# A change to a kernel

A Trainium2 kernel in raw Bass. Each change is traced through the code before it is run; then its result is given, and at the end why.

## The inputs

The reference program's inputs, by name, type and shape:

~~~text
x: float32 [2, 1024, 256]
ctx_1024: float32 [2, 77, 256]
fside_1x16xSxS2_0: float32 [1, 16, 1024, 77]
mask_Bx1x1xS2_ff0: float32 [2, 1, 1, 77]
L0_attn_Wq: float32 [256, 256]
L0_attn_Wk: float32 [256, 256]
L0_attn_Wv: float32 [256, 256]
L0_attn_Wff: float32 [256, 256]
L0_attn_bff: float32 [256]
L0_xattn_Wq: float32 [256, 1024]
L0_xattn_Wk: float32 [256, 1024]
L0_xattn_Wv: float32 [256, 1024]
L0_xattn_Wo: float32 [1024, 256]
L0_xattn_bo: float32 [256]
L0_ffn_ln_g: float32 [256]
L0_ffn_ln_b: float32 [256]
L0_ffn_attn_w: float32 [256, 256]
L0_ffn_attn_b: float32 [256]
L0_ffn_gate_w: float32 [256, 8]
L0_ffn_w1: float32 [8, 256, 1024]
L0_ffn_b1: float32 [8, 1024]
L0_ffn_w2: float32 [8, 1024, 256]
L0_ffn_b2: float32 [8, 256]
L0_ffn_next_w: float32 [256, 256]
L0_ffn_next_b: float32 [256]
L1_attn_adj_rows: int32 [32768]
L1_attn_adj_cols: int32 [32768]
L1_attn_adj_vals: float32 [32768]
L1_attn_wq: float32 [256, 64]
L1_attn_wk: float32 [256, 64]
L1_attn_wv_w: float32 [256, 256]
L1_attn_wv_b: float32 [256]
L1_attn_qkv_w: float32 [256, 1536]
L1_attn_out_w: float32 [512, 256]
L1_attn_out_b: float32 [256]
L1_attn_conv_w: float32 [8, 1, 33, 1]
L1_xattn_Wq: float32 [256, 1024]
L1_xattn_Wk: float32 [256, 1024]
L1_xattn_Wv: float32 [256, 1024]
L1_xattn_Wo: float32 [1024, 256]
L1_ffn_Wg: float32 [8, 256, 256]
L1_ffn_Wu: float32 [8, 256, 256]
L1_ffn_Wd: float32 [8, 256, 256]
L1_ffn_Wr: float32 [256, 8]
L1_ffn_temperature: float32 [1]
~~~

## The kernel

This version passes the check below. Parts that the changes do not touch are left out, as marked.

~~~python
import math
from contextlib import ExitStack
import numpy as np
import concourse.bass as bass
from concourse import mybir
F32 = mybir.dt.float32
F32R = mybir.dt.float32r
BF16 = mybir.dt.bfloat16
I32 = mybir.dt.int32
ALU = mybir.AluOpType
ACT = mybir.ActivationFunctionType
AX = mybir.AxisListType.X
class Signal:
    def __init__(self, sem, raised=0):
        self.sem, self.raised, self.base, self.step = sem, raised, raised, 1
    def up(self):
        self.raised += self.step
        return self.sem, self.step
    def take(self, step):
        self.base, self.step = self.raised, step
# ... lines 21 to 27 left out
    def wait_ge(self, signal, n):
        self.wait_value(signal, signal.base + n * signal.step)
# ... lines 30 to 33 left out
    def step(self, ins, signal=None):
        signal = signal or self.order
        ins.then_inc(*signal.up())
        self.wait_ge(signal, signal.count)
# ... lines 38 to 45 left out
        orders = [self.lasting() for _ in range(5)]
        self.pe, self.dve, self.act, self.pool, self.sp = [
            Engine(e, o) for e, o in zip((nc.tensor, nc.vector, nc.scalar, nc.gpsimd, nc.sync), orders)]
        self.orders = orders
        self.ends, self.stages, self.begin = [], 0, self.lasting()
    def lasting(self, step=1):
        return self.idle.pop(0).take(step)
    def semaphore_for(self, step=1):
# ... lines 54 to 56 left out
    def signals(self, n, step=1):
        return [self.semaphore_for(step) for _ in range(n)]
    def landing(self):
        return self.semaphore_for(16)
# ... lines 61 to 81 left out
    def sb(self, c, name, shape, dt=F32):
        self.places[name] = self.nc.sbuf_base
        return c.enter_context(self.nc.sbuf_tensor(name, shape, dt))
    def over(self, name, first, skip, shape, dt=F32R):
        return self.nc.alloc_sbuf_tensor_at(name, shape, dt, offset=self.places[first] + skip)
def mm(pe, o, l, r, first=True, last=True):
    return pe.e.matmul(o, l, r, start=first, stop=last, skip_group_check=True)
def tt(v, o, a, b, op):
    return v.e.tensor_tensor(o, a, b, op)
def ts(v, o, a, s1, s2, op0, op1):
    if op1 is None:
        return v.e.tensor_scalar(o, a, s1, None, op0)
    return v.e.tensor_scalar(o, a, s1, s2, op0, op1)
def sst(v, o, a, s, b, op0, op1):
    return v.e.scalar_tensor_tensor(out=o, in0=a, scalar=s, in1=b, op0=op0, op1=op1)
# ... lines 97 to 100 left out
def dma(q, o, i):
    return q.e.dma_start(raw(o), raw(i))
# ... lines 103 to 112 left out
        self.K = K
        nc, sb = K.nc, K.sb
# ... lines 115 to 169 left out
        ins = ts(v, self.PL[:, 2:3], self.PL[:, 0:1], 64.0, None, ALU.is_lt, None)
# ... lines 171 to 175 left out
        ins = ts(v, self.PL[:, 2:3], self.PL[:, 2:3], 2.0 ** 100, None, ALU.mult, None)
# ... lines 177 to 194 left out
        ins = ts(v, self.GP[:, 1:2], self.PL[:, 0:1], -log4, 95 * log4, ALU.mult, ALU.add)
# ... lines 196 to 258 left out
    def send(self, g, n=1, lots=4):
        for _ in range(n):
            k = self.sent
            if k < 256 and k // 64 < lots:
                self.sent += 1
                g.wait_ge(self.ready_dve, k // 64 + 1)
                g.wait_ge(self.zero_out, 17)
                if k:
                    g.wait_ge(self.added[(k - 1) % 2], (k - 1) // 2 + 1)
                g.e.indirect_dma_start(self.adj, bass.IndirectOffsetOnAxis(ap=self.IXE[:, k:k + 1], axis=0),
                                       self.EE[:, k:k + 1], None,
                                       compute_op=ALU.add).then_inc(*self.added[k % 2].up())
def transposed(K, pe, src, k, bk, done):
    pe.e.transpose(K.bank(bk)[:, 0:128], src[:, k, 0:128], K.ident[:, :])
    pe.e.transpose(K.bank(bk)[:, 128:256], src[:, k, 128:256], K.ident[:, :]).then_inc(*done.up())
def halves(ap):
    return ap.rearrange("p (c n) -> p c n", c=2)
# ... lines 276 to 287 left out
    SA = K.SA
    for i in range(16):
        before(i)
        ins = v.e.bn_stats(SA[:, i, 0:6], K.X[:, i, :])
    v.step(ins)
    for i in range(16):
        ins = v.e.bn_aggr(SA[:, i, 6:8], SA[:, i, 0:6])
# ... lines 295 to 300 left out
def standard(K, v, i, dst):
    return v.e.tensor_scalar(dst, K.X[:, i, :], K.SA[:, i, 6:7], K.SA[:, i, 8:9], ALU.subtract, ALU.mult)
def stage_a(K, block):
    A, X, XT, ident, bank = K.A, K.X, K.XT, K.ident, K.bank
    pe, v, s, g, sp = K.pe, K.dve, K.act, K.pool, K.sp
    c = ExitStack()
    sb = K.sb
# ... lines 308 to 340 left out
    xt_pe, xt_act, prep_pe, prep_act, prep_dve, prepv_pe, prepv_act = K.signals(7)
    smax_pe, smax_dve, mrow_dve, mrow_pe, mt_act, st_pe, st_act, pv_pe = K.signals(8)
    cx_in, ct_pe, ct_act = K.landing(), K.semaphore_for(), K.semaphore_for()
    ou_act, sel_pe, rb_dve, rq_dve, out_pe, out_dve, var_dve, sd_act, norm_done, xn_pe, xn_act = K.signals(11)
# ... lines 345 to 395 left out
        step = 4
# ... lines 397 to 464 left out
        elif job[0] in ("st", "xt", "prep", "prep_v", "turn", "ctx", "m") or job[0] == "sums":
# ... lines 466 to 479 left out
        free = {}
# ... lines 481 to 484 left out
        for _ in range(16):
# ... lines 486 to 680 left out
        S, parts = ((QS, (0, 1, 0)), (KS, (2, 2, 3)))[part % 2]
# ... lines 682 to 687 left out
        cols = slice(512 * half, 512 * half + 512)
# ... lines 689 to 769 left out
        g.step(g.e.affine_select(out=ident[:, :], in_=ident[:, :], compare_op=ALU.not_equal, fill=1.0, base=0,
                                 pattern=[[-1, 128]], channel_multiplier=1), ident_pool)
# ... lines 772 to 778 left out
        g.step(g.e.affine_select(out=sel[:, :].rearrange("p (a b) -> p a b", a=4),
                                 in_=sel[:, :].rearrange("p (a b) -> p a b", a=4),
                                 compare_op=ALU.not_equal, fill=1.0, base=-16, pattern=[[-32, 4], [0, 32]],
                                 channel_multiplier=1), sel_pool)
# ... lines 783 to 881 left out
    def __init__(self, K, WQ, WK, WV=None, WO=None):
# ... lines 883 to 892 left out
def stage_ctx(K, block, pre, scale, W, gate=None):
    A, X, XT, CT, bank = K.A, K.X, K.XT, K.CT, K.bank
    pe, v, s, g, sp = K.pe, K.dve, K.act, K.pool, K.sp
# ... lines 896 to 898 left out
    def sb(c, name, shape, area=None):
        if first:
            return K.sb(c, name, shape)
        area = area or ROOM
        size = 4 * math.prod(shape[1:])
        area[1] += -(-size // 32) * 32
        return K.over(name, area[0], area[1] - -(-size // 32) * 32, shape, F32)
# ... lines 906 to 933 left out
    kp_pe, kp_copy, vp_pe, vp_act, wt_pe, wt_dve, wt_act, m_pe, m_dve, m_act = K.signals(10)
    u_pe, u_dve, u_act, s_pe, sub_dve, max_dve, exp_act, p_dve, turn_pe, turn_act = K.signals(10)
    wo_pe, y_dve, yb_dve, bm_pool, xt_pe, xt_act, xl_dve, var_dve, sd_act = K.signals(9)
# ... lines 937 to 1036 left out
        free = {}
# ... lines 1038 to 1387 left out
class Shares:
    def __init__(self, K):
        W = K.over("c_WS", "LS", 0, [128, 2, 2, 2, 128])
        self.WS = [[W[:, w, part, :, :] for part in range(2)] for w in range(2)]
        self.W0, self.act, self.dve = K.W0, K.lasting(), K.lasting()
        self.XT = K.XT
# ... lines 1394 to 1406 left out
    def coarse_x(self, s, k, h):
        cols = slice(512 * h, 512 * h + 512)
        s.e.copy(self.XV[0][:, k, cols], self.XT[:, k, cols]).then_inc(*self.x_act.up())
    def fine_x(self, v, k, h):
        cols = slice(512 * h, 512 * h + 512)
        v.wait_ge(self.x_act, 2 * k + h + 1)
        tt(v, self.XV[1][:, k, cols], self.XT[:, k, cols], self.XV[0][:, k, cols].bitcast(F32), ALU.subtract).then_inc(*self.x_dve.up())
def stage_c(K, block):
    A, X, XT, ident, bank = K.A, K.X, K.XT, K.ident, K.bank
    pe, v, s, g, sp = K.pe, K.dve, K.act, K.pool, K.sp
    E = K.edges
    c = ExitStack()
    sb = K.sb
# ... lines 1420 to 1440 left out
    XH = [K.coarse[:, k, :] for k in range(2)]
# ... lines 1442 to 1454 left out
    wo_pe, wo_dve, var_dve, sd_act, norm_done, stat_dve, xt_pe, xt_act = K.signals(8)
    W = 32
# ... lines 1457 to 1584 left out
    ROOTS = (slice(0, 8), *(slice(t, t + 1) for t in range(8, 16)))
    def turn_bank(t):
        return 7 if t < 8 else 6 + t % 2
# ... lines 1588 to 1596 left out
    def tensor(_):
        K.behind(pe)
        free = {}
# ... lines 1600 to 1602 left out
        def product(w, P, bk, src):
# ... lines 1604 to 1609 left out
            parts = [(W, part, k) for k in range(2) for W, part in (
# ... lines 1611 to 1614 left out
        for job in jobs:
            kind, *a = job
            if kind == "prep_k":
                P, half = a
# ... lines 1619 to 1633 left out
            elif kind == "s":
                w, j = a
                P = w // 2
# ... lines 1637 to 1652 left out
            elif kind == "st":
                w, kt = a
                P, t = w // 2, 8 * w + kt
                bk = 2 + 2 * (t % 2)
                cols = slice(kt * 128, kt * 128 + 128)
# ... lines 1658 to 1701 left out
            elif kind in ("prep_v", "prep_w"):
# ... lines 1703 to 1706 left out
                cols = slice(512 * h, 512 * h + 512)
# ... lines 1708 to 1712 left out
                else:
# ... lines 1714 to 1716 left out
                    parts = [(x[:, k, tile], W, k) for k in range(2) for x, W in (
# ... lines 1718 to 1743 left out
    def vector(_):
        K.behind(v)
        for job in jobs:
            kind, *a = job
            if kind == "fine":
                P, w = a
                K.shares.fine(v, P, w)
            elif kind == "split_v":
                h, = a
                cols = slice(512 * h, 512 * h + 512)
                v.wait_ge(wvh_act, h + 1)
                tt(v, WVS[1][:, :, cols], W0.WV[:, :, cols], WVS[0][:, :, cols].bitcast(F32), ALU.subtract).then_inc(*wvl_dve.up())
            elif kind == "prep_k":
                P, half = a
                cols = slice(half * 512, half * 512 + 512)
# ... lines 1759 to 1823 left out
            elif kind == "norm":
# ... lines 1825 to 1828 left out
                v.e.bn_aggr(K.SA[:, t, 6:8], K.SA[:, t, 0:6]).then_inc(*stat_dve.up())
    def scalar(_):
        K.behind(s)
        for job in jobs:
            kind, *a = job
            if kind == "coarse":
                P, w = a
                if P and w:
                    s.wait_ge(k_pe, 2 * P)
                elif P:
                    s.wait_ge(q_pe, 2 * P)
# ... lines 1840 to 1842 left out
            elif kind == "split_v":
                h, = a
                cols = slice(512 * h, 512 * h + 512)
                s.e.copy(WVS[0][:, :, cols], W0.WV[:, :, cols]).then_inc(*wvh_act.up())
            elif kind == "prep_k":
                P, half = a
                cols = slice(half * 512, half * 512 + 512)
                s.wait_ge(k_pe, nth[job])
                if P > 1:
                    s.wait_ge(st_pe, 16 * (P - 1))
                s.e.copy(KH[P % 2][:, cols], bank(prep_bank(P, True))).then_inc(*kh_act.up())
# ... lines 1854 to 1884 left out
            elif kind == "turn_x":
# ... lines 1886 to 1891 left out
                s.e.copy(halves(K.LS[:, kt % 4, :]), halves(bank(x_bank(b, kt))[:, 0:256])).then_inc(*xv_act.up())
# ... lines 1893 to 1898 left out
            elif kind == "root":
                r, = a
                s.wait_ge(var_dve, r + 1)
                s.e.activation(K.SA[:, ROOTS[r], 9], K.SA[:, ROOTS[r], 7], ACT.Sqrt,
                               bias=K.epsc[:, 0:1]).then_inc(*sd_act.up())
            elif kind == "turn":
                t, = a
                s.wait_ge(xt_pe, t + 1)
                s.e.copy(XT[:, :, t * 128:t * 128 + 128], halves(bank(turn_bank(t))[:, 0:256])).then_inc(*xt_act.up())
# ... lines 1908 to 1933 left out
    def sync(_):
        K.behind(sp)
        for job in jobs:
# ... lines 1937 to 1973 left out
            elif kind == "recip":
# ... lines 1975 to 1980 left out
                for h in range(2):
                    dma(sp, RB[w % 2][64 * h:64 * h + 64, :],
                        rdram[64 * h:64 * h + 64, :].rearrange("p k -> (p k)").rearrange("(o n) -> o n", o=1).broadcast_to(
# ... lines 1984 to 1986 left out
def row(K, name, n=256):
    return K.A[name].rearrange("(o d) -> o d", o=1).broadcast_to([128, n])
class Consts:
    def __init__(self, K):
        self.CR = K.over("f_CR", "LS", 0, [84, 128], F32)
        self.AW = K.over("f_AW", "LS", 512, [128, 2, 256], F32)
        self.cr_in, self.aw_in = K.lasting(16), K.lasting(16)
    def load(self, sp, A):
        for place, name in ((slice(0, 64), "L0_ffn_b1"), (slice(64, 80), "L0_ffn_b2")):
            dma(sp, self.CR[place, :], A[name].rearrange("e (f p) -> (e f) p", p=128)).then_inc(*self.cr_in.up())
        for place, name in ((slice(80, 82), "L0_ffn_ln_g"), (slice(82, 84), "L0_ffn_ln_b")):
            dma(sp, self.CR[place, :], A[name].rearrange("(f p) -> f p", p=128)).then_inc(*self.cr_in.up())
        dma(sp, self.AW[:, :, :], A["L0_ffn_attn_w"].rearrange("(c p) n -> p c n", p=128)).then_inc(*self.aw_in.up())
def stage_f(K, block):
    A, X, XT, bank = K.A, K.X, K.XT, K.bank
# ... lines 2002 to 2017 stand in the diff
    rows_in, nw_in, ahead_in = [K.landing() for _ in range(3)]
# ... lines 2019 to 2055 stand in the diff
                yield "wt", w, j
        for n in range(12, 16):
            yield "xt", n
        for j in range(2):
# ... lines 2060 to 2066 stand in the diff
        pe.e.transpose(bank(0)[:, 0:84], CR[:, :], K.ident[0:84, 0:84]).then_inc(*cc_pe.up())
        for job in jobs:
            kind, *a = job
# ... lines 2070 to 2133 stand in the diff
            elif kind == "wt":
# ... lines 2135 to 2143 stand in the diff
                        ins = pe.e.transpose(bank(K.ahead.wt_bank(w, j))[:, 256 * q + 128 * k:256 * q + 128 * k + 128],
                                             K.ahead.WA[:, k, 512 * w + 128 * p:512 * w + 128 * p + 128], K.ident[:, :])
                ins.then_inc(*wt_pe.up())
    def vector(_):
        K.behind(v)
# ... lines 2149 to 2155 stand in the diff
        v.step(v.e.reciprocal(SA[:, :, 8], SA[:, :, 9]))
        for i in range(3):
            norm(i)
        v.wait_ge(cc_pe, 1)
        v.e.tensor_copy(CC[:, :], bank(0)[:, 0:84]).then_inc(*cc_dve.up())
        norm(3)
        for job in jobs:
            kind, *a = job
            if kind == "a":
                t, = a
# ... lines 2166 to 2188 stand in the diff
                if r:
# ... lines 2190 to 2221 stand in the diff
        v.wait_ge(wt_pe, 2)
        v.e.tensor_copy(*K.ahead.turned(1, 0)).then_inc(*K.ahead.wt_dve.up())
        v.wait_ge(xt_act, 16)
        for m in range(2):
            ins = landmarks(m, 6, 8)
        ins.then_inc(*xl_dve.up())
        v.wait_ge(wt_pe, 4)
        v.e.tensor_copy(*K.ahead.turned(1, 1)).then_inc(*K.ahead.wt_dve.up())
    def landmarks(m, first, last):
        a, b = 8 * m + first, 8 * m + last
        return v.e.tensor_reduce(K.ahead.XL[:, :, 8 * a:8 * b],
                                 XT[:, :, 128 * a:128 * b].rearrange("p c (m l) -> p c m l", l=16), AX, ALU.add)
    def scalar(_):
        K.behind(s)
        s.e.activation(SA[:, :, 9], SA[:, :, 7], ACT.Sqrt, bias=K.epsc[:, 0:1]).then_inc(*sd_act.up())
        s.wait_ge(cc_dve, 1)
        for job in jobs:
            kind, *a = job
            if kind == "turn":
# ... lines 2241 to 2265 stand in the diff
                s.wait_ge(var_dve, r + 1)
                s.e.activation(by_half[:, :, es, 9], by_half[:, :, es, 7], ACT.Sqrt, bias=K.epsc[:, 0:1]).then_inc(*root_act.up())
            elif kind == "xt":
                n, = a
                i = tiles[n]
                s.wait_ge(xt_pe, n + 1)
                s.e.copy(XT[:, :, i * 128:i * 128 + 128], halves(bank(xt_bank(n))[:, 0:256])).then_inc(*xt_act.up())
            elif kind == "wt_copy":
                w, j = a
                s.wait_ge(wt_pe, 2 * j + w + 1)
# ... lines 2276 to 2292 stand in the diff
            if e == 3:
                K.ahead.load(sp, A, ahead_in)
    K.run(block, tensor, vector, scalar, gpsimd, sync)
    c.close()
class Ahead:
    def __init__(self, K, c, WO):
        sb = K.sb
# ... lines 2300 to 2303 left out
        self.TT = sb(c, "d_TT", [128, 8, 160])
        self.VBB = sb(c, "d_VBB", [128, 256])
        self.OBB = sb(c, "d_OBB", [128, 256])
        self.XL = sb(c, "d_XL", [128, 2, 128])
        self.WT = [WO[:, 4 * w:4 * w + 4, :] for w in range(2)]
# ... lines 2309 to 2315 stand in the diff
    def load(self, sp, A, landed):
        for name, W in (("L1_attn_qkv_w", self.WA[:, :, :]), ("L1_attn_wv_w", self.WVW[:, :, :]),
                        ("L1_attn_out_w", self.WOUT[:, :, :]), ("L1_attn_wq", self.WQK[:, :, 0:64]),
                        ("L1_attn_wk", self.WQK[:, :, 64:128])):
            dma(sp, W, A[name].rearrange("(c p) n -> p c n", p=128)).then_inc(*landed.up())
        dma(sp, self.TT[:, :, :], A["conv_toeplitz"]).then_inc(*landed.up())
        dma(sp, self.VBB[:, :], row(self.K, "L1_attn_wv_b")).then_inc(*landed.up())
        dma(sp, self.OBB[:, :], row(self.K, "L1_attn_out_b")).then_inc(*landed.up())
def stage_d(K, block, W1, tiles):
    A, X, XT, bank = K.A, K.X, K.XT, K.bank
    pe, v, s, g, sp = K.pe, K.dve, K.act, K.pool, K.sp
    adj = K.edges.adj
    H = K.ahead
# ... lines 2329 to 2331 left out
    sb = K.sb
    VV = sb(c, "d_VV", [128, 8, 512])
    EN = sb(c, "d_EN", [128, 16, 256])
# ... lines 2335 to 2343 left out
    M = {n: sb(c2, "d_" + n, [128, 4, 64]) for n in ("AT", "z", "zT", "xzT", "t", "I4", "W3", "W2")}
# ... lines 2345 to 2353 left out
    WQ, WK, WV, WO = tiles
# ... lines 2355 to 2358 left out
    WT, wt_act, wt_dve = H.WT, H.wt_act, H.wt_dve
# ... lines 2360 to 2362 left out
    a2_pe, a2s_dve, a2e_act, a2_dve, col_pe, rm_dve, rmt_pe, inv_dve, sc_pe, sc_dve, at_pe, at_dve, z0_dve = K.signals(13)
# ... lines 2364 to 2367 left out
    o_pe, o_act, o_dve, e_pe, eb_dve, en_dve, en_pool, et_pe, et_act = K.signals(9)
# ... lines 2369 to 2394 left out
    def schedule():
# ... lines 2396 to 2432 left out
        for half in range(2):
            for p in range(4):
                yield "o", half, p
# ... lines 2436 to 2454 left out
        elif job[0] in ("e", "et", "qk", "adj"):
            place[job] = {"e": 0, "et": 2, "qk": 4, "adj": 6}[job[0]] + job[1] % 2
    def low(i):
        return bank(i)[:, 0:256].rearrange("p (a n) -> p a n", n=64)
    def high(i):
# ... lines 2460 to 2466 stand in the diff
        def product(o, left, right, done):
            for p in range(4):
                for h in range(2):
                    rows = slice(64 * h, 64 * h + 64)
                    ins = mm(pe, o[rows, p, :], left[rows, p, :], right[rows, p, :])
            ins.then_inc(*done.up())
        for job in jobs:
# ... lines 2474 to 2484 left out
            elif kind == "a2":
                pe.wait_ge(l_act, 2)
                for bp in range(8):
                    b, p = divmod(bp, 4)
                    for h in range(2):
                        rows = slice(64 * h, 64 * h + 64)
# ... lines 2491 to 2493 left out
            elif kind == "v":
                i, = a
                for k in range(2):
                    ins = mm(pe, bank(bk), XT[:, k, 128 * i:128 * i + 128], WA[:, k, 1024:1536], k == 0, k == 1)
                ins.then_inc(*v_pe.up())
                free[bk] = [(v_act, i + 1)]
            elif kind == "m":
                w, k = a
                pe.wait_ge(wt_dve if w else wt_act, 2)
# ... lines 2503 to 2515 left out
            elif kind == "rm":
# ... lines 2517 to 2519 left out
                pe.e.transpose(bank(2)[0:1, 128:256], RM[:, 1:2], K.ident[:, :]).then_inc(*rmt_pe.up())
# ... lines 2521 to 2617 left out
            elif kind == "o":
                half, p = a
# ... lines 2620 to 2633 left out
                ins.then_inc(*o_pe.up())
                free[bk] = [(o_dve if p % 2 else o_act, nth[job] // 2 if p % 2 else (nth[job] + 1) // 2)]
            elif kind == "e":
# ... lines 2637 to 2640 left out
                pe.wait_ge(o_dve, 2 * (i // 4 + 1))
# ... lines 2642 to 2674 left out
    def vector(_):
# ... lines 2676 to 2682 left out
        for job in jobs:
# ... lines 2684 to 2780 left out
                v.e.tensor_copy(M["W2"][:, :, :], low(2)).then_inc(*w2_dve.up())
            elif kind == "o":
                half, p = a
# ... lines 2784 to 2817 left out
    def scalar(_):
        K.behind(s)
        for job in jobs:
# ... lines 2821 to 2867 left out
            elif kind == "o":
                half, p = a
# ... lines 2870 to 2914 left out
class Gate:
    def __init__(self, K, EN, VB, al):
        self.K, self.EN, self.VB, self.al, self.SG = K, EN, VB, al, K.LS
        self.NM = K.stt[:, 0, 0:4]
    def signals(self):
        K = self.K
        self.sig_act, self.sq_act, self.dif_dve, self.mul_dve, self.mul_pool, self.mix_dve, self.mix_stat = K.signals(7)
        self.sd_act, self.rs_dve, self.x_act, self.x_dve, self.xt_pe, self.xt_act = K.signals(6)
    def mixed(self, engine, i):
        engine.wait_ge(self.mul_pool if i % 2 else self.mul_dve, i // 2 + 1)
    def vector(self, n):
        v, EN, X, SA, al = self.K.dve, self.EN, self.K.X, self.K.SA, self.al
# ... lines 2927 to 2945 left out
    ROOTS = (slice(0, 4), slice(4, 16))
    def roots_dve(self, r):
        v, SA = self.K.dve, self.K.SA
        tiles = self.ROOTS[r]
# ... lines 2950 to 2964 left out
    def roots_act(self, r):
        s, SA = self.K.act, self.K.SA
        tiles = self.ROOTS[r]
# ... lines 2968 to 2970 left out
        s, X = self.K.act, self.K.X
# ... lines 2972 to 2991 left out
class Experts:
    def __init__(self, K, tiles):
        WQ, WK, WV, WO = [t[:, :, :].rearrange("p a n -> p (a n)") for t in tiles]
# ... lines 2995 to 3014 left out
def stage_h(K, block, out):
    A, X, XT, SA, bank = K.A, K.X, K.XT, K.SA, K.bank
    pe, v, s, g, sp = K.pe, K.dve, K.act, K.pool, K.sp
    Q = K.experts
    c = ExitStack()
    sb = K.sb
    WH = sb(c, "h_WH", [128, 8, 3, 2, 256], F32R)
    WL = sb(c, "h_WL", [128, 8, 3, 2, 256], F32R)
    XH = [sb(c, f"h_XH{i}", [128, 2, 512], F32R) for i in range(2)]
    XLo = [sb(c, f"h_XL{i}", [128, 2, 512], F32R) for i in range(2)]
    HH = [sb(c, f"h_HH{i}", [128, 2, 512], F32R) for i in range(2)]
    HL = [sb(c, f"h_HL{i}", [128, 2, 512], F32R) for i in range(2)]
# ... lines 3027 to 3035 left out
    up_pe, silu_act, pr_dve, hh_act, hl_dve, down_pe, acc_dve = K.signals(7)
    var_dve, sd_act, nm_dve, x_dve, x_act = K.signals(5)
# ... lines 3038 to 3074 left out
    def tensor(_):
        K.behind(pe)
        for job in jobs:
# ... lines 3078 to 3080 left out
            elif kind == "up":
                n, = a
                tb, e = divmod(n, 8)
                for i in range(2):
                    for w in range(2):
# ... lines 3086 to 3090 left out
                        parts = [(W, x, k) for k in range(2) for W, x in ((WH, XH), (WL, XH), (WH, XLo))]
# ... lines 3092 to 3094 left out
            elif kind == "down":
# ... lines 3096 to 3099 left out
                for i in range(4):
# ... lines 3101 to 3104 left out
                    parts = [(h, W, k) for k in range(2) for h, W in ((HH, WH), (HH, WL), (HL, WH))]
# ... lines 3106 to 3254 left out
        g.step(g.e.affine_select(out=LT[:, :, :], in_=LT[:, :, :], compare_op=ALU.is_ge, fill=1.0, base=0, pattern=[[-1, 8], [1, 8]],
                          channel_multiplier=0), lt_pool)
# ... lines 3257 to 3270 left out
def build(nc, A, out):
    with ExitStack() as ctx:
        K = Kernel(nc, ctx, A)
        PS = ctx.enter_context(nc.psum_tensor("PS", [128, 4096], F32))
        K.bank = lambda i, n=1: PS[:, 512 * i:512 * (i + n)]
        K.X = K.sb(ctx, "X", [128, 16, 256])
        K.XT = K.sb(ctx, "XT", [128, 2, 2048])
        K.ident = K.sb(ctx, "ident", [128, 128])
        K.epsc = K.sb(ctx, "epsc", [128, 1])
        K.onesf = K.sb(ctx, "onesf", [128, 128])
        K.ZB = K.sb(ctx, "ZB", [128, 256])
        K.stt = K.sb(ctx, "stt", [128, 4, 16])
        K.LS = K.sb(ctx, "LS", [128, 4, 256])
        K.SA = K.sb(ctx, "SA", [128, 16, 10])
        K.CT = K.sb(ctx, "CT", [128, 2, 154])
        K.EE = K.sb(ctx, "e_EE", [128, 256])
        K.IXE = K.sb(ctx, "e_IX", [128, 256], I32)
        parts = ExitStack()
        K.HL = [K.sb(parts, f"a_{n}", [128, 1024], F32R) for n in ("QH", "QL", "KH", "KL")]
        QH, QL, KH, KL = [t[:, :].bitcast(F32) for t in K.HL]
        K.W0 = Weights(K, (QH, QL), (KH, KL))
        ectx = ExitStack()
        K.edges = Edges(K, ectx)
        with nc.Block() as block:
# ... lines 3295 to 3309 left out
            WQ, WK, WV = [K.sb(last, "g_" + n, [128, 2, 1024]) for n in ("WQ", "WK", "WV")]
# ... lines 3311 to 3354 left out
~~~

## The check

Each version is built for the chip and then run in the instruction-level simulator with its race detector on. The run must end, and the outputs must be finite and agree with the reference within bounds. A version can fail by a data race, a semaphore race, a deadlock, NaN or inf, wrong values, a read of memory that it has not written, or a refusal by the build. The simulator fills memory that was never written with NaN and refuses most reads of bytes that still belong to an earlier tile.

## Change 1, to the kernel above

~~~diff
--- before.py
+++ after.py
@@ -2002,16 +2002,27 @@
     pe, v, s, g, sp = K.pe, K.dve, K.act, K.pool, K.sp
     c = ExitStack()
     sb = K.sb
-    GT = sb(c, "f_GT", [128, 2, 2048])
-    NW = sb(c, "f_NW", [128, 2, 256])
+    GH = [sb(c, f"f_GH{i}", [128, 2, 2, 128], F32R) for i in range(3)]
+    GL = [sb(c, f"f_GL{i}", [128, 2, 2, 128], F32R) for i in range(3)]
     AB = sb(c, "f_AB", [128, 256])
     NBB = sb(c, "f_NB", [128, 256])
     W1 = [sb(c, f"f_W1{i}", [128, 2, 1024]) for i in range(2)]
     W2 = [sb(c, f"f_W2{i}", [128, 8, 256]) for i in range(2)]
-    HT = [sb(c, f"f_HT{i}", [128, 8, 256]) for i in range(2)]
-    YT = [sb(c, f"f_YT{i}", [128, 2, 256]) for i in range(2)]
+    W1L = [K.over(f"f_W1L{i}", f"f_W1{i}", 0, [128, 2, 1024]) for i in range(2)]
+    W2L = [K.over(f"f_W2L{i}", f"f_W2{i}", 0, [128, 8, 256]) for i in range(2)]
+    W1H = [K.over(f"f_W1H{i}", "a_QH", 8192 * i, [128, 2, 1024]) for i in range(2)]
+    W2H = [K.over(f"f_W2H{i}", "a_QH", 16384 + 8192 * i, [128, 8, 256]) for i in range(2)]
+    NW = sb(c, "f_NW", [128, 2, 256])
+    NWL = K.over("f_NWL", "f_NW", 0, [128, 2, 256])
+    NWH = sb(c, "f_NWH", [128, 2, 256], F32R)
+    HT = [sb(c, f"f_HT{i}", [128, 2, 256]) for i in range(4)]
+    HTL = [K.over(f"f_HTL{i}", f"f_HT{i}", 0, [128, 2, 256]) for i in range(4)]
+    HTH = [sb(c, f"f_HTH{i}", [128, 2, 256], F32R) for i in range(4)]
+    YTH = [sb(c, f"f_YTH{i}", [128, 2, 256], F32R) for i in range(2)]
+    YTL = [sb(c, f"f_YTL{i}", [128, 2, 256], F32R) for i in range(2)]
     TN = sb(c, "f_TN", [128, 4, 256])
     TM = sb(c, "f_TM", [128, 4, 256])
+    FM = sb(c, "f_FM", [128, 4, 256])
     CC = sb(c, "f_CC", [128, 84])
     CR, AW = K.consts.CR, K.consts.AW
     cr_in, aw_in = K.consts.cr_in, K.consts.aw_in
@@ -2019,37 +2030,50 @@
     w1_in = [K.landing() for _ in range(2)]
     w2_in = [K.landing() for _ in range(2)]
     cc_pe, cc_dve, sd_act, n_dve, nt_pe, nt_act = K.signals(6)
-    a_pe, a_dve, at_dve, gt_pe, gt_act = K.signals(5)
-    h_pe, h_act, y_pe, y_dve, o_pe, o_dve, gelu_act, sum_dve = K.signals(8)
+    a_pe, a_dve, at_dve, gt_pe, gt_act, gl_dve = K.signals(6)
+    w1h_act, w1l_dve, w2h_act, w2l_dve, nwh_act, nwl_dve = K.signals(6)
+    h_pe, h_act, hh_act, hl_dve, y_pe, yh_act, yl_dve, o_pe, o_dve, gelu_act, sum_dve = K.signals(11)
     var_dve, root_act, x_dve, xt_pe, xt_act, xl_dve, wt_pe = K.signals(7)
-    gt_pair = [GT[:, k, :].rearrange("p (m t) -> p m t", m=2) for k in range(2)]
     SA = K.SA
     by_half = SA[:, :, :].rearrange("p (m e) n -> p m e n", m=2)
+    x_pair = X[:, :, :].rearrange("p (m e) d -> p m e d", m=2)
     tiles = [e + 8 * m for e in range(8) for m in range(2)]
     LATE = (slice(0, 6), slice(6, 8))
     def schedule():
-        for i in range(20):
-            if i < 16:
-                yield "turn", i
-            if 2 <= i < 18:
-                yield "a", i - 2
-            if i >= 4:
-                yield "turn_g", i - 4
-        for e in range(8):
-            n = 0
-            for f in range(8):
-                yield "h", e, f
-                if e == 7:
-                    yield "xt", f
-            for d in range(2):
-                yield "y", e, d
-                if e == 7:
-                    yield "xt", 8 + 2 * d
-                    yield "xt", 9 + 2 * d
-            if e == 6:
+        for kind, i in (("turn", 0), ("turn", 1), ("turn", 2), ("a", 0), ("turn", 3), ("a", 1), ("turn_g", 0), ("a", 2),
+                        ("turn_g", 1), ("a", 3), ("turn_g", 2), ("turn_g", 3)):
+            yield kind, i
+            if kind == "turn_g" and i in (1, 3):
+                yield "split1", 0, i // 2
+        for P in range(34):
+            e, p = divmod(P, 4)
+            if P == 1:
+                yield "split_n",
+            if P < 32:
+                yield "h", P
+                if e < 6:
+                    i = 2 * e + 4
+                    for kind, n in ((("turn", i),), (("a", i), ("turn", i + 1)), (("turn_g", i), ("a", i + 1)),
+                                    (("turn_g", i + 1),))[p]:
+                        yield kind, n
+                if p < 2:
+                    yield "split2", e, p
+                elif e < 7:
+                    yield "split1", e + 1, p - 2
+            if P == 32:
+                yield "marks", 0
+            if P >= 2:
+                yield "y", P - 2
+            if P == 33:
+                yield "marks", 1
+            if p == 2 and e:
+                yield "o", e - 1
+            if P == 26:
                 yield "root", 0
-            for m in range(2):
-                yield "o", e, m
+            if 29 <= P < 33:
+                for n in range(3):
+                    yield "xt", 3 * (P - 29) + n
+        yield "o", 7
         yield "root", 1
         for j in range(2):
             for w in range(2):
@@ -2060,7 +2084,17 @@
             yield "wt_copy", 0, j
     jobs = list(schedule())
     def xt_bank(n):
-        return 7 if n < 12 else (7, 0, 1, 2)[n - 12]
+        return (0, 1, 2, 6)[n - 12] if n > 11 else 5 + n % 2
+    def turn_bank(i):
+        return 5 if i > 3 else (0, 1, 2, 7)[i]
+    def a_bank(i):
+        return 6 if i > 3 else (4, 5, 6, 3)[i]
+    def back_bank(i):
+        return 5 if i > 3 else (0, 1, 4, 7)[i]
+    def cols(i):
+        return slice(128 * tiles[i], 128 * tiles[i] + 128)
+    def gated(G, i):
+        return G[i // 2 % 3][:, :, i % 2, :]
     def tensor(_):
         K.behind(pe)
         pe.wait_ge(cr_in, 4)
@@ -2070,64 +2104,78 @@
             if kind == "turn":
                 i, = a
                 pe.wait_ge(n_dve, i + 1)
-                if i > 1:
-                    pe.wait_ge(nt_act, 2 * (i - 1))
-                transposed(K, pe, TN, i % 4, 2 + i % 2, nt_pe)
+                if i > 4 and i % 2:
+                    pe.wait_ge(nt_act, 2 * i)
+                elif i > 4:
+                    pe.wait_ge(gl_dve, i)
+                transposed(K, pe, TN, i % 4, turn_bank(i), nt_pe)
             elif kind == "a":
                 t, = a
-                bk = 4 + t % 2
                 pe.wait_ge(nt_act, 2 * (t + 1))
                 pe.wait_ge(aw_in, 1)
-                if t > 1:
-                    pe.wait_ge(a_dve, t - 1)
-                mm(pe, bank(bk)[:, 0:256], XT[:, 0, 128 * t:128 * t + 128], AW[:, 0, :], True, False)
-                mm(pe, bank(bk)[:, 0:256], XT[:, 1, 128 * t:128 * t + 128], AW[:, 1, :], False, True).then_inc(*a_pe.up())
+                if t > 4:
+                    pe.wait_ge(a_dve, t)
+                o = bank(a_bank(t))[:, 0:256]
+                mm(pe, o, XT[:, 0, cols(t)], AW[:, 0, :], True, False)
+                mm(pe, o, XT[:, 1, cols(t)], AW[:, 1, :], False, True).then_inc(*a_pe.up())
             elif kind == "turn_g":
                 t, = a
                 pe.wait_ge(at_dve, t + 1)
-                if t > 1:
-                    pe.wait_ge(gt_act, t - 1)
-                transposed(K, pe, TM, t % 4, 6 + t % 2, gt_pe)
+                if t > 3 and t % 2:
+                    pe.wait_ge(gl_dve, t)
+                elif t > 3:
+                    pe.wait_ge(nt_act, 2 * (t + 2))
+                transposed(K, pe, FM, t % 4, back_bank(t), gt_pe)
             elif kind == "h":
-                e, f = a
-                bk = f % 3
-                n = 8 * e + f
-                pe.wait_ge(w1_in[e % 2], e // 2 + 1)
-                pe.wait_ge(gt_act, 16)
+                P, = a
+                e, p = divmod(P, 4)
+                pe.wait_ge(w1l_dve, 2 * e + p // 2 + 1)
+                pe.wait_ge(gl_dve, 2 * e + 2)
                 pe.wait_ge(cc_dve, 1)
-                if f > 2:
-                    pe.wait_ge(h_act, n - 2)
-                elif e:
-                    pe.wait_ge(h_act, 8 * (e - 1) + (6 + f if f < 2 else 5) + 1)
-                for k in range(2):
-                    ins = mm(pe, bank(bk)[:, 0:256].rearrange("p (m t) -> p m t", m=2), W1[e % 2][:, k, 128 * f:128 * f + 128],
-                             gt_pair[k][:, :, 128 * e:128 * e + 128], k == 0, k == 1)
-                ins.then_inc(*h_pe.up())
+                for f in (2 * p, 2 * p + 1):
+                    n = 8 * e + f
+                    if n > 2:
+                        pe.wait_ge(h_act, n - 2)
+                    parts = [(W, G, k) for k in range(2) for W, G in ((W1H, GH), (W1L, GH), (W1H, GL))]
+                    for q, (W, G, k) in enumerate(parts):
+                        ins = mm(pe, bank(n % 3)[:, 0:256], W[e % 2][:, k, 128 * f:128 * f + 128],
+                                 G[e % 3][:, k, :, :].rearrange("p m t -> p (m t)"), q == 0, q == 5)
+                    ins.then_inc(*h_pe.up())
             elif kind == "y":
-                e, d = a
-                pe.wait_ge(w2_in[e % 2], e // 2 + 1)
-                if e:
-                    pe.wait_ge(y_dve, 2 * e - 1 + d)
-                for f in range(8):
-                    pe.wait_ge(h_act, 8 * e + f + 1)
-                    ins = mm(pe, bank(3 + d)[:, 0:256], W2[e % 2][:, f, 128 * d:128 * d + 128], HT[e % 2][:, f, :], f == 0, f == 7)
+                P, = a
+                e, p = divmod(P, 4)
+                pe.wait_ge(w2l_dve, 2 * e + p // 2 + 1)
+                pe.wait_ge(hl_dve, P + 1)
+                if e > 1:
+                    pe.wait_ge(yl_dve, 2 * (e - 1))
+                for d in range(2):
+                    parts = [(W, h, j) for j in range(2) for W, h in ((W2H, HTH), (W2L, HTH), (W2H, HTL))]
+                    for q, (W, h, j) in enumerate(parts):
+                        ins = mm(pe, bank(3 + e % 2)[:, 256 * d:256 * d + 256], W[e % 2][:, 2 * p + j, 128 * d:128 * d + 128],
+                                 h[P % 4][:, j, :], p == 0 and q == 0, p == 3 and q == 5)
                 ins.then_inc(*y_pe.up())
             elif kind == "o":
-                e, m = a
-                pe.wait_ge(y_dve, 2 * (e + 1))
-                pe.wait_ge(nw_in, 1)
+                e, = a
+                pe.wait_ge(yl_dve, 2 * (e + 1))
+                pe.wait_ge(nwl_dve, 1)
                 if e:
-                    pe.wait_ge(o_dve, 2 * e - 1 + m)
-                for k in range(2):
-                    ins = mm(pe, bank(5 + m)[:, 0:256], YT[e % 2][:, k, 128 * m:128 * m + 128], NW[:, k, :], k == 0, k == 1)
+                    pe.wait_ge(o_dve, e)
+                for m in range(2):
+                    parts = [(y, N, k) for k in range(2) for y, N in ((YTH, NWH), (YTH, NWL), (YTL, NWH))]
+                    for q, (y, N, k) in enumerate(parts):
+                        ins = mm(pe, bank(7)[:, 256 * m:256 * m + 256], y[e % 2][:, k, 128 * m:128 * m + 128], N[:, k, :],
+                                 q == 0, q == 5)
                 ins.then_inc(*o_pe.up())
             elif kind == "xt":
                 n, = a
                 pe.wait_ge(x_dve, n + 1)
-                if n < 13:
-                    pe.wait_ge(gt_act, 16)
-                    if n:
-                        pe.wait_ge(xt_act, n)
+                if 1 < n < 12:
+                    pe.wait_ge(xt_act, n - 1)
+                elif n < 2:
+                    pe.wait_ge(gl_dve, 16)
+                    pe.wait_ge(a_dve, 16)
+                elif n == 15:
+                    pe.wait_ge(xt_act, 12)
                 else:
                     pe.wait_ge(h_act, 64)
                 transposed(K, pe, X, tiles[n], xt_bank(n), xt_pe)
@@ -2135,9 +2183,10 @@
                 w, j = a
                 pe.wait_ge(ahead_in, 8)
                 if j:
-                    pe.wait_ge(o_dve, 15 + w)
+                    pe.wait_ge(xt_act, 12)
+                    pe.wait_ge(o_dve, 8)
                 else:
-                    pe.wait_ge(y_dve, 15 + w)
+                    pe.wait_ge(yl_dve, 16)
                 for q in range(2):
                     for k in range(2):
                         p = 2 * j + q
@@ -2149,7 +2198,7 @@
         def norm(i):
             if i > 3:
                 v.wait_ge(nt_pe, i - 3)
-            standard(K, v, i, TN[:, i % 4, :]).then_inc(*n_dve.up())
+            standard(K, v, tiles[i], TN[:, i % 4, :]).then_inc(*n_dve.up())
         def normed(n):
             standard(K, v, tiles[n], X[:, tiles[n], :]).then_inc(*x_dve.up())
         v.wait_ge(sd_act, 1)
@@ -2166,23 +2215,52 @@
                 v.wait_ge(a_pe, t + 1)
                 if t > 3:
                     v.wait_ge(gt_pe, t - 3)
-                tt(v, TM[:, t % 4, :], bank(4 + t % 2)[:, 0:256], X[:, t, :], ALU.add).then_inc(*a_dve.up())
-                v.wait_ge(a_dve, t + 1)
-                v.wait_ge(rows_in, 2)
-                tt(v, TM[:, t % 4, :], TM[:, t % 4, :], AB[:, :], ALU.add).then_inc(*at_dve.up())
+                tt(v, FM[:, t % 4, :], bank(a_bank(t))[:, 0:256], X[:, tiles[t], :], ALU.add).then_inc(*a_dve.up())
                 if t + 4 < 16:
                     norm(t + 4)
+                v.wait_ge(a_dve, t + 1)
+                v.wait_ge(rows_in, 1)
+                tt(v, FM[:, t % 4, :], FM[:, t % 4, :], AB[:, :], ALU.add).then_inc(*at_dve.up())
+            elif kind == "turn_g":
+                t, = a
+                v.wait_ge(gt_act, t + 1)
+                tt(v, gated(GL, t), halves(bank(back_bank(t))[:, 0:256]), gated(GH, t).bitcast(F32),
+                   ALU.subtract).then_inc(*gl_dve.up())
+            elif kind == "split1":
+                e, i = a
+                half = slice(512 * i, 512 * i + 512)
+                v.wait_ge(w1h_act, 2 * e + i + 1)
+                tt(v, W1L[e % 2][:, :, half], W1[e % 2][:, :, half], W1H[e % 2][:, :, half].bitcast(F32),
+                   ALU.subtract).then_inc(*w1l_dve.up())
+            elif kind == "split2":
+                e, i = a
+                fs = slice(4 * i, 4 * i + 4)
+                v.wait_ge(w2h_act, 2 * e + i + 1)
+                tt(v, W2L[e % 2][:, fs, :], W2[e % 2][:, fs, :], W2H[e % 2][:, fs, :].bitcast(F32),
+                   ALU.subtract).then_inc(*w2l_dve.up())
+            elif kind == "split_n":
+                v.wait_ge(nwh_act, 1)
+                tt(v, NWL[:, :, :], NW[:, :, :], NWH[:, :, :].bitcast(F32), ALU.subtract).then_inc(*nwl_dve.up())
+            elif kind == "h":
+                P, = a
+                v.wait_ge(hh_act, P + 1)
+                tt(v, HTL[P % 4][:, :, :], HT[P % 4][:, :, :], HTH[P % 4][:, :, :].bitcast(F32),
+                   ALU.subtract).then_inc(*hl_dve.up())
             elif kind == "y":
-                e, d = a
-                v.wait_ge(y_pe, 2 * e + d + 1)
-                if e > 1:
-                    v.wait_ge(o_pe, 2 * (e - 1))
-                ts(v, YT[e % 2][:, d, :], bank(3 + d)[:, 0:256], CC[:, 64 + 2 * e + d:65 + 2 * e + d], None, ALU.add,
-                   None).then_inc(*y_dve.up())
-                if e == 7 and d == 0:
-                    for m in range(2):
-                        v.wait_ge(xt_act, 10)
-                        landmarks(m, 0, 5)
+                P, = a
+                e, p = divmod(P, 4)
+                if p == 3:
+                    if e > 1:
+                        v.wait_ge(o_pe, e - 1)
+                    for d in range(2):
+                        by, bias = bank(3 + e % 2)[:, 256 * d:256 * d + 256], CC[:, 64 + 2 * e + d:65 + 2 * e + d]
+                        v.wait_ge(yh_act, 2 * e + d + 1)
+                        sst(v, YTL[e % 2][:, d, :], by, bias, YTH[e % 2][:, d, :].bitcast(F32), ALU.add,
+                            ALU.subtract).then_inc(*yl_dve.up())
+            elif kind == "marks":
+                m, = a
+                v.wait_ge(xt_act, 10)
+                landmarks(m, 0, 5)
             elif kind == "root":
                 r, = a
                 es = LATE[r]
@@ -2190,32 +2268,31 @@
                     v.step(v.e.bn_aggr(SA[:, 15, 6:8], SA[:, 15, 0:6]), var_dve)
                 v.wait_ge(root_act, r + 1)
                 v.step(v.e.reciprocal(by_half[:, :, es, 8], by_half[:, :, es, 9]))
-                for n in range(12 if r else 0, 16 if r else 6):
+                for n in range(12 if r else 0, 16 if r else 3):
                     normed(n)
-            elif kind == "h":
-                e, f = a
-                if e == 7 and f < 6:
-                    normed(6 + f)
+            elif kind == "xt":
+                n, = a
+                if n < 9:
+                    normed(3 + n)
             elif kind == "o":
-                e, m = a
-                i = e + 8 * m
-                n = 2 * e + m
-                tm = TM[:, i % 4, :]
-                v.wait_ge(o_pe, n + 1)
-                v.wait_ge(gt_pe, 16)
-                if m:
-                    v.wait_ge(sum_dve, n)
-                elif e > 3:
-                    v.wait_ge(sum_dve, 2 * (e - 3))
-                tt(v, tm, bank(5 + m)[:, 0:256], NBB[:, :], ALU.add).then_inc(*o_dve.up())
-                v.wait_ge(gelu_act, n + 1)
-                tt(v, X[:, i, :], X[:, i, :], tm, ALU.add).then_inc(*sum_dve.up())
-                v.wait_ge(sum_dve, n + 1)
-                v.step(v.e.bn_stats(SA[:, i, 0:6], X[:, i, :]))
-                if n < 15:
-                    ins = v.e.bn_aggr(SA[:, i, 6:8], SA[:, i, 0:6])
-                    if n == 11:
-                        ins.then_inc(*var_dve.up())
+                e, = a
+                pair = TM[:, 2 * (e % 2):2 * (e % 2) + 2, :]
+                v.wait_ge(o_pe, e + 1)
+                if e > 1:
+                    v.wait_ge(sum_dve, e - 1)
+                v.wait_ge(rows_in, 2)
+                tt(v, pair, halves(bank(7)), NBB[:, :].unsqueeze(1).broadcast_to([128, 2, 256]), ALU.add).then_inc(*o_dve.up())
+                v.wait_ge(gelu_act, e + 1)
+                tt(v, x_pair[:, :, e, :], x_pair[:, :, e, :], pair, ALU.add).then_inc(*sum_dve.up())
+                v.wait_ge(sum_dve, e + 1)
+                for i in (e, e + 8):
+                    ins = v.e.bn_stats(SA[:, i, 0:6], X[:, i, :])
+                v.step(ins)
+                for i in (e, e + 8):
+                    if i < 15:
+                        ins = v.e.bn_aggr(SA[:, i, 6:8], SA[:, i, 0:6])
+                if e == 5:
+                    ins.then_inc(*var_dve.up())
         v.wait_ge(xt_act, 12)
         for m in range(2):
             landmarks(m, 5, 6)
@@ -2241,25 +2318,52 @@
                 i, = a
                 s.wait_ge(nt_pe, i + 1)
                 for k in range(2):
-                    s.e.activation(XT[:, k, i * 128:i * 128 + 128], bank(2 + i % 2)[:, 128 * k:128 * k + 128], ACT.Identity,
+                    s.e.activation(XT[:, k, cols(i)], bank(turn_bank(i))[:, 128 * k:128 * k + 128], ACT.Identity,
                                    bias=CC[:, 82 + k:83 + k], scale=CC[:, 80 + k:81 + k]).then_inc(*nt_act.up())
             elif kind == "turn_g":
                 t, = a
                 s.wait_ge(gt_pe, t + 1)
-                s.e.copy(GT[:, :, t * 128:t * 128 + 128], halves(bank(6 + t % 2)[:, 0:256])).then_inc(*gt_act.up())
+                s.e.copy(gated(GH, t), halves(bank(back_bank(t))[:, 0:256])).then_inc(*gt_act.up())
+            elif kind == "split1":
+                e, i = a
+                half = slice(512 * i, 512 * i + 512)
+                s.wait_ge(w1_in[e % 2], e // 2 + 1)
+                s.e.copy(W1H[e % 2][:, :, half], W1[e % 2][:, :, half]).then_inc(*w1h_act.up())
+            elif kind == "split2":
+                e, i = a
+                fs = slice(4 * i, 4 * i + 4)
+                s.wait_ge(w2_in[e % 2], e // 2 + 1)
+                s.e.copy(W2H[e % 2][:, fs, :], W2[e % 2][:, fs, :]).then_inc(*w2h_act.up())
+            elif kind == "split_n":
+                s.wait_ge(nw_in, 1)
+                s.e.copy(NWH[:, :, :], NW[:, :, :]).then_inc(*nwh_act.up())
             elif kind == "h":
-                e, f = a
-                n = 8 * e + f
-                s.wait_ge(h_pe, n + 1)
-                if e > 1:
-                    s.wait_ge(y_pe, 2 * (e - 1))
-                s.e.activation(HT[e % 2][:, f, :], bank(f % 3)[:, 0:256], ACT.Gelu,
-                               bias=CC[:, 8 * e + f:8 * e + f + 1]).then_inc(*h_act.up())
+                P, = a
+                e, p = divmod(P, 4)
+                for j in range(2):
+                    n = 2 * P + j
+                    s.wait_ge(h_pe, n + 1)
+                    if P > 3:
+                        s.wait_ge(y_pe, P - 3)
+                    s.e.activation(HT[P % 4][:, j, :], bank(n % 3)[:, 0:256], ACT.Gelu,
+                                   bias=CC[:, n:n + 1]).then_inc(*h_act.up())
+                s.wait_ge(h_act, 2 * P + 2)
+                s.e.copy(HTH[P % 4][:, :, :], HT[P % 4][:, :, :]).then_inc(*hh_act.up())
+            elif kind == "y":
+                P, = a
+                e, p = divmod(P, 4)
+                if p == 3:
+                    s.wait_ge(y_pe, P + 1)
+                    if e > 1:
+                        s.wait_ge(o_pe, e - 1)
+                    for d in range(2):
+                        s.e.activation(YTH[e % 2][:, d, :], bank(3 + e % 2)[:, 256 * d:256 * d + 256], ACT.Identity,
+                                       bias=CC[:, 64 + 2 * e + d:65 + 2 * e + d]).then_inc(*yh_act.up())
             elif kind == "o":
-                e, m = a
-                i = e + 8 * m
-                s.wait_ge(o_dve, 2 * e + m + 1)
-                s.e.activation(TM[:, i % 4, :], TM[:, i % 4, :], ACT.Gelu).then_inc(*gelu_act.up())
+                e, = a
+                pair = TM[:, 2 * (e % 2):2 * (e % 2) + 2, :]
+                s.wait_ge(o_dve, e + 1)
+                s.e.activation(pair, pair, ACT.Gelu).then_inc(*gelu_act.up())
             elif kind == "root":
                 r, = a
                 es = LATE[r]
@@ -2276,17 +2380,21 @@
                 s.e.copy(*K.ahead.turned(w, j)).then_inc(*K.ahead.wt_act.up())
     def gpsimd(_):
         K.behind(g)
-        K.edges.send(g, 40)
+        K.edges.send(g, 34)
     def sync(_):
         K.behind(sp)
         def load(name, W, landed):
             dma(sp, W, A[name].rearrange("(c p) n -> p c n", p=128)).then_inc(*landed.up())
-        dma(sp, AB[:, :], row(K, "L0_ffn_attn_b")).then_inc(*rows_in.up())
-        dma(sp, NBB[:, :], row(K, "L0_ffn_next_b")).then_inc(*rows_in.up())
         for e in range(8):
             if e > 1:
-                sp.wait_ge(y_pe, 2 * (e - 1))
+                sp.wait_ge(h_pe, 8 * (e - 1))
+            if e == 0:
+                dma(sp, AB[:, :], row(K, "L0_ffn_attn_b")).then_inc(*rows_in.up())
+            elif e == 1:
+                dma(sp, NBB[:, :], row(K, "L0_ffn_next_b")).then_inc(*rows_in.up())
             dma(sp, W1[e % 2][:, :, :], A["L0_ffn_w1"][e].rearrange("(c p) n -> p c n", p=128)).then_inc(*w1_in[e % 2].up())
+            if e > 1:
+                sp.wait_ge(y_pe, 4 * (e - 1))
             dma(sp, W2[e % 2][:, :, :], A["L0_ffn_w2"][e].rearrange("(c p) n -> p c n", p=128)).then_inc(*w2_in[e % 2].up())
             if e == 1:
                 load("L0_ffn_next_w", NW[:, :, :], nw_in)
@@ -2309,7 +2417,7 @@
         self.wt_act, self.wt_dve = K.lasting(), K.lasting()
         self.K = K
     def wt_bank(self, w, j):
-        return 3 + 2 * j + w
+        return (3, 5, 4, 7)[2 * w + j]
     def turned(self, w, j):
         return (self.WT[w][:, 2 * j:2 * j + 2, :],
                 self.K.bank(self.wt_bank(w, j)).rearrange("p (q n) -> p q n", q=2))
@@ -2460,7 +2568,7 @@
         return bank(i)[:, 256:512].rearrange("p (a n) -> p a n", n=64)
     def tensor(_):
         K.behind(pe)
-        free = {4: [(wt_dve, 1)], 5: [(wt_act, 2)], 6: [(wt_dve, 2)]}
+        free = {4: [(wt_dve, 1)], 5: [(wt_act, 2)], 7: [(wt_dve, 2)]}
         def bank_free(bk):
             for signal, n in free.get(bk, ()):
                 pe.wait_ge(signal, n)
~~~

### Trace

1. The diff, in order.
- Buffers: GT, the old HT and YT go. GH/GL (three each), W1L/W2L (over W1/W2), W1H/W2H (over `a_QH`), NWL/NWH, HT/HTL/HTH, YTH/YTL and FM arrive.
- Signals: `gl_dve`, the w1/w2/nw splits, `hh_act`, `hl_dve`, `yh_act`, `yl_dve`.
- Schedule: pairs P = 0..33, gating folded into the expert loop; new bank functions.
- Tensor: three-product matmuls for h, y and o; new waits for turn, a, turn_g, xt and wt.
- Vector: FM replaces TM in the gate, `rows_in` is waited at 1 then 2, low parts are subtracted, o is paired.
- Scalar: high parts are copied, and YTH comes from bank 3 or 4.
- GpSimd: `send(g, 34)`. Sync: AB and NBB loads move into the expert loop.
- Ahead: `wt_bank` becomes (3,5,4,7). Stage d: `free` names bank 7 in place of 6.

2. Space. Removed: 16384 + 16384 + 4096 = 36864 bytes. Added: GH/GL 12288, NWH 2048, HT 8192, HTH 8192, YTH/YTL 8192, FM 4096 = 43008. Growth is 6144 bytes per partition; the total cannot be formed. W1H/W2H span 32768 bytes from `a_QH`, whose four tiles are 16384. What lies in the next 16384 (the `Weights` tiles after it) and whether it is dead in this stage is in left-out lines, so no fault can be read there.

3. Gate banks, first trips. turn 0..3 use 0, 1, 2, 7; a 0..3 use 4, 5, 6, 3; turn_g 0..3 use 0, 1, 4, 7. Could turn_g 3 overwrite bank 7 before ACT reads turn 3? PE has already run a(3), which waits `nt_act` 8. Bank 4 for turn_g 2 was drained by a(0), and `at_dve` 3 follows `a_dve` 1. These close.

4. Gate banks later. Bank 5 carries turn 4, turn 5, turn_g 4, turn_g 5, turn 6. turn 5 waits `nt_act` 10 (turn 4 read), turn_g 4 waits `nt_act` 12 (turn 5 read), turn_g 5 waits `gl_dve` 5, turn 6 waits `gl_dve` 6. Bank 6: a(t) waits `a_dve` t. The last pair, turn_g 14 and 15, waits `nt_act` 32 and `gl_dve` 15. No gap.

5. h, y, o. h(0) waits `gl_dve` 2, so banks 0 and 1 are drained. Bank n%3 waits `h_act` n-2. GH has three slots: turn_g for expert e+3 writes the slot of e; at e = 0, P = 2 turn_g 4 writes slot 2, unused before. turn_g 6 at P = 6 writes slot 0, and its `at_dve` chain runs through a(6), whose `nt_act` follows PE work issued after h(3). PE matmuls complete in order, so that close holds. HT[P%4] waits `y_pe` P-3.

6. Weight reuse. W1 for e = 2 reloads W1[0] after `h_pe` 8, the eighth block of expert 0; W2 after `y_pe` 4. W1H is rewritten by ACT only after `w1_in`, which follows `h_pe` 8. The landing waits `w1_in[e % 2]` at e//2+1 meet one DMA in flight per semaphore, because the next is issued only after matmuls that needed the previous one. Sound.

7. `rows_in`. Before, both loads were issued and the only printed wait was `v.wait_ge(rows_in, 2)`, needing 32, all increments. Now sync at e = 0 issues `dma(sp, AB[:, :], ...)`, W1[0], W2[0]; at e = 1 the wait `if e > 1` does not apply, so `dma(sp, NBB[:, :], ...)` follows at once on the same `rows_in`. DVE at t = 0 runs `v.wait_ge(rows_in, 1)`, which is base + 16, and then reads AB. Is something ordering the NBB load after that wait? Sync has no wait between them, and W1[1] has no gate either. AB and NBB can both be in flight.

8. What that does to the count. The Trainium skill's DMA page states that a DMA's increment of 16 is made of separate per-engine increments, that completion is not FIFO per issuing engine, and that two DMAs in flight sharing one semaphore let a wait for 16 pass before the first has landed. So 16 can be reached by part of AB and part of NBB, or by NBB alone. The wait can be met by different increments, and the AB read is unordered with the AB write on such a schedule. Compare `cr_in` waited at 4 of 4 and `ahead_in` at 8 of 8: those take the full total. `send` alternates two `added` signals with a wait on the previous. Only `rows_in` takes a partial count with two loads loose. The suspicion does not close.

9. y evacuation. ACT does `activation(YTH..., d=0)` then d = 1, both from bank 3 + e%2. DVE waits `yh_act` 2e+d+1, so at d = 0 it may read columns 0..255 of the bank while ACT reads 256..511. The skill's PSUM page counts reads against reads by two engines in one bank and quadrant as a collision. This is a second open place, though later in the run and dependent on whether the check treats read pairs as a conflict.

10. o and TM. Bank 7 o(e) waits `o_dve` e. TM slot pair e%2 waits `sum_dve` e-1. The `halves(bank(7))` shape is [128,2,256], matching the broadcast NBB; `rows_in` 2 is the full total there. YTL's `sst` has one PSUM input and SBUF CC and YTH: legal.

11. Tail. Banks 5 and 6 for xt 0, 1 wait `gl_dve` 16 and `a_dve` 16; xt n then waits `xt_act` n-1. xt 12..14 use banks 0..2 after `h_act` 64; xt 15 on bank 6 waits `xt_act` 12. wt j = 0 uses 3, 4 after `yl_dve` 16; j = 1 uses 5, 7 after `xt_act` 12 and `o_dve` 8. Stage d's `free` names 4, 5, 7 accordingly. No cycle appears.

12. Weighing. The `rows_in` partial wait stands in program structure on every schedule and is met at the first gate tile, before the y evacuation. The shared read of bank 3 or 4 ranks second. The forecast is a semaphore race on `rows_in`.

Verdict before the run: it fails with a semaphore race (chance of passing: 17 in 100).

### Result

The version failed with a data race.

~~~text
PsumBankConflict: PSUM bank conflict (core 0): PE WRITE(PS) and the earlier DVE READ(PS) both use PSUM bank 0, partitions 0-31, and nothing orders them: the earlier instruction is DVE instruction #1356 and engine PE is only synchronized with DVE instructions through #1353.
Prior Instruction I-19219 : DVE TensorCopy wait:S[s80]>=3 out=[dt.float32@f_CC_set:[[84, 128], [1, 84]]] in=[dt.float32@PS_set:[[4096, 128], [1, 84]]]  update:S[s81]++1
Current Instruction I-17956 :  PE Matmult wait:S[s83]>=2 out=[dt.float32@PS_set:[[4096, 128], [1, 128]]] in=[dt.float32@ident_set:[[128, 128], [1, 128]], dt.float32@f_TN_set:[[1024, 128], [1, 128]]] start_tensor_calc=True stop_tensor_calc=True is_transpose=True tile_size=(128, 128) tile_position=(0, 0) 
~~~

## Trying a fix

DVE #1356 copies `bank(0)[:, 0:84]` to `CC`; its wait on s80 is `cc_pe`, its update s81 `cc_dve`. The PE line is `turn` 0: s83 is `n_dve`, whose count 1 covers only `norm(0)`, #1353; `norm(1)` and `norm(2)` precede the copy. The new `turn_bank` moved this turn from bank 2 to bank 0, which step 3 overlooked. PE must wait for `cc_dve` before the job loop; bank 0 then stays usable.

The same missing bank order stands in the y evacuation (step 9): DVE should wait for both ACT reads. Two other faults are mended: `rows_in` 1 is a partial count (steps 7 and 8), and in `y` the start at d = 1 clears the whole bank's written-bits, so d = 0's next pair overwrites its sum.

~~~diff
--- before.py
+++ after.py
@@ -2100,4 +2100,5 @@
         pe.wait_ge(cr_in, 4)
         pe.e.transpose(bank(0)[:, 0:84], CR[:, :], K.ident[0:84, 0:84]).then_inc(*cc_pe.up())
+        pe.wait_ge(cc_dve, 1)
         for job in jobs:
             kind, *a = job
@@ -2153,5 +2154,5 @@
                     for q, (W, h, j) in enumerate(parts):
                         ins = mm(pe, bank(3 + e % 2)[:, 256 * d:256 * d + 256], W[e % 2][:, 2 * p + j, 128 * d:128 * d + 128],
-                                 h[P % 4][:, j, :], p == 0 and q == 0, p == 3 and q == 5)
+                                 h[P % 4][:, j, :], d == 0 and p == 0 and q == 0, p == 3 and q == 5)
                 ins.then_inc(*y_pe.up())
             elif kind == "o":
@@ -2220,5 +2221,5 @@
                     norm(t + 4)
                 v.wait_ge(a_dve, t + 1)
-                v.wait_ge(rows_in, 1)
+                v.wait_ge(rows_in, 2)
                 tt(v, FM[:, t % 4, :], FM[:, t % 4, :], AB[:, :], ALU.add).then_inc(*at_dve.up())
             elif kind == "turn_g":
@@ -2255,5 +2256,5 @@
                     for d in range(2):
                         by, bias = bank(3 + e % 2)[:, 256 * d:256 * d + 256], CC[:, 64 + 2 * e + d:65 + 2 * e + d]
-                        v.wait_ge(yh_act, 2 * e + d + 1)
+                        v.wait_ge(yh_act, 2 * e + 2)
                         sst(v, YTL[e % 2][:, d, :], by, bias, YTH[e % 2][:, d, :].bitcast(F32), ALU.add,
                             ALU.subtract).then_inc(*yl_dve.up())
~~~

`cc_dve` 1 puts the copy before every turn; the copy needs only `cc_pe` and earlier norms, so no cycle forms. `rows_in` 2 is the full total, both loads being issued without a gate. ACT raises both `yh_act` counts without DVE. One start per expert clears bank 3 or 4 for both halves. No space or count changes. What remains is the left-out memory under `W1H` and `W2H`, and bank 6 at the entry to stage d. Chance of passing: 70 in 100.

The patched version passed the check.

The run confirms that `pe.wait_ge(cc_dve, 1)` cures the reported race; the patched version was not run on a chip. The other three hunks were never tested alone. Waiting for `rows_in` 2 also holds the gate for NBB; a landing of its own would avoid that. `yh_act` 2e + 2 gives up the overlap of DVE's d = 0 subtraction with ACT's d = 1 read.

The forecast's "only `cc_pe` and earlier norms" omits `v.wait_ge(sd_act, 1)`, and "without DVE" is false: `y_pe` needs earlier `hl_dve`. Neither forms a cycle.

## Why change 1 failed

Before the change, bank 0 was first rewritten by an `h` matmul behind `pe.wait_ge(cc_dve, 1)`.

The deciding rule is on the Trainium skill's PSUM page: a TensorE write and a VectorE read of one bank and quadrant must be ordered. That page measures such an overlap on trn2 as `PSUM_COLLISION`, in which the reader mostly gets wrong data, so a chip on which the two accesses meet can give wrong results; CC could also hold turn 0's data.

The trace in hindsight. Step 3 went wrong. It checked turns, a and turn_g against each other but left out the set-up users of bank 0, the two `bank(0)[:, 0:84]` lines. Step 12's forecast of a semaphore race on `rows_in` fails with it, since turn 0 precedes the first gate tile.

Steps 5 and 9 also missed the second `start` in bank 3 + e%2. That it loses pair 0's sum for d = 0 follows from the PSUM page (not run in the failing version).

The `rows_in` fault of steps 7 and 8 holds: nothing orders the NBB increments after the wait or after the increments that it counts. The shared-bank read of step 9 holds by the PSUM page. Neither was reached in the failing version, so whether the check would report them is not shown. The patched version has none of these.

To carry over. When a change gives stages new PSUM banks, list every user of each bank, set-up transposes and copies before the loop included, and find the wait that orders its last reader before the next PE write, and likewise any other two accesses to one bank and quadrant by two different engines, two reads included. Check also that no two open accumulation groups share a bank and quadrant when each has its own start.
